# A change to a kernel

A Trainium2 kernel in raw Bass. Each change is traced through the code before it is run; then its result is given, and at the end why.

## The inputs

From the reference program:

~~~python
kernel_name = 'mk_flamingo_gated_d4_seqx_r4_5de89a'
~~~

The reference program's inputs, by name, type and shape:

~~~text
x: float32 [2, 1024, 256]
ctx_1024: float32 [2, 154, 256]
g_xattn: float32 [4]
g_ffn: float32 [4]
L0_xattn_Wq: float32 [256, 256]
L0_xattn_bq: float32 [256]
L0_xattn_Wks: float32 [256, 256]
L0_xattn_bks: float32 [256]
L0_xattn_Wvs: float32 [256, 256]
L0_xattn_bvs: float32 [256]
L0_xattn_Wkc: float32 [256, 256]
L0_xattn_bkc: float32 [256]
L0_xattn_Wvc: float32 [256, 256]
L0_xattn_bvc: float32 [256]
L0_xattn_Wo: float32 [256, 256]
L0_xattn_bo: float32 [256]
L0_ffn_Wg: float32 [256, 8]
L0_ffn_bg: float32 [8]
L0_ffn_W1: float32 [8, 256, 256]
L0_ffn_b1: float32 [8, 256]
L0_ffn_W2: float32 [8, 256, 256]
L0_ffn_b2: float32 [8, 256]
L1_xattn_ln_gamma: float32 [256]
L1_xattn_ln_beta: float32 [256]
L1_xattn_w_q: float32 [256, 1024]
L1_xattn_w_kv: float32 [256, 2048]
L1_xattn_w_out: float32 [1024, 256]
L1_xattn_b_out: float32 [256]
L1_xattn_gate: float32 [1]
L1_ffn_w_gate: float32 [16, 256]
L1_ffn_w1_e: float32 [16, 128, 256]
L1_ffn_w3_e: float32 [16, 128, 256]
L1_ffn_w2_e: float32 [16, 256, 128]
L1_ffn_w1_s: float32 [256, 256]
L1_ffn_w3_s: float32 [256, 256]
L1_ffn_w2_s: float32 [256, 256]
L2_xattn_Wq: float32 [256, 256]
L2_xattn_bq: float32 [256]
L2_xattn_Wk: float32 [256, 256]
L2_xattn_bk: float32 [256]
L2_xattn_Wv: float32 [256, 256]
L2_xattn_bv: float32 [256]
L2_xattn_Wp: float32 [256, 256]
L2_xattn_bp: float32 [256]
L2_ffn_wqkv: float32 [2, 256, 1536]
L2_ffn_q_scale: float32 [2, 64]
L2_ffn_k_scale: float32 [2, 64]
L2_ffn_wo: float32 [2, 512, 256]
L2_ffn_ln_g: float32 [2, 256]
L2_ffn_ln_b: float32 [2, 256]
L2_ffn_w1: float32 [2, 256, 1364]
L2_ffn_b1: float32 [2, 1364]
L2_ffn_w2: float32 [2, 682, 256]
L2_ffn_b2: float32 [2, 256]
L3_ffn_gate_w: float32 [1024, 256]
L3_ffn_up_w: float32 [1024, 256]
L3_ffn_down_w: float32 [256, 1024]
L3_ffn_s_in: float32 [1]
L3_ffn_s_in_down: float32 [1]
~~~

## The kernel

This version passes the check below. Parts that the changes do not touch are left out, as marked.

~~~python
from contextlib import ExitStack
from itertools import zip_longest
import numpy as np
import concourse.bass as bass
from concourse import mybir
F32 = mybir.dt.float32
BF16 = mybir.dt.bfloat16
I32 = mybir.dt.int32
F32R = mybir.dt.float32r
ALU = mybir.AluOpType
ACT = mybir.ActivationFunctionType
AX = mybir.AxisListType
P = 128
D = 256
C = D // P
B, S = 2, 1024
NTOK = B * S
T = NTOK // P
G = 4
GT = T // G
GN = NTOK // G
SC = 154
CT = [P, SC - P]
EPS = 1e-5
PASSES = [(0, 0), (0, 1), (1, 0)]
class Steps:
    def __init__(self, eng, sem):
        self.eng, self.sem, self.n = eng, sem, 0
# ... lines 29 to 31 left out
    def settle(self):
        if self.n:
            self.eng.wait_ge(self.sem, self.n)
class Net:
    def __init__(self, nc, ctx):
        self.nc, self.ctx = nc, ctx
        self.names = 0
        self.ended = []
    def sb(self, ctx, name, shape, dt=F32):
        self.names += 1
        return ctx.enter_context(self.nc.sbuf_tensor(f"{name}_{self.names}", shape, dt))
    def sem(self, ctx, name):
        self.names += 1
        s = self.nc.alloc_semaphore(f"{name}_{self.names}")
        ctx.callback(self.ended.append, s)
        return s
    def reclaim(self):
# ... lines 49 to 55 stand in the diff
        mv = net.sb(ctx, "mean_var", [P, T, 2])
        ve = net.sb(ctx, "var_eps", [P, T])
        sd = net.sb(ctx, "sd", [P, T])
        rs = net.sb(ctx, "rstd", [P, T])
        xn = keep if keep is not None else net.sb(ctx, "xn", [P, T, D])
        vec = net.sem(ctx, "ln_vec")
        var_ready = net.sem(ctx, "var_ready")
        sd_ready = net.sem(ctx, "sd_ready")
# ... lines 64 to 94 stand in the diff
                pe.wait_ge(xn_ready, GT * (g + 1))
                for c in range(C):
                    for i in range(GT):
                        ins = pe.transpose(net.ps[:, g * C + c, i * P:(i + 1) * P],
                                           xn[:, g * GT + i, c * P:(c + 1) * P], net.ident[:])
# ... lines 100 to 108 stand in the diff
                    dst = xT[:, c, g * GN:(g + 1) * GN]
                    if gain is None:
                        act.copy(dst, net.ps[:, g * C + c, :])
                    else:
                        act.activation(dst, net.ps[:, g * C + c, :], ACT.Identity,
                                       bias=shift[:, c:c + 1], scale=gain[:, c:c + 1])
def products(pe, out, lhsT, rhs, start, stop):
    for n, (a, b) in enumerate(PASSES):
        ins = pe.matmul(out, lhsT(a).bitcast(F32R), rhs(b).bitcast(F32R), start=start and n == 0,
                        stop=stop and n == len(PASSES) - 1, skip_group_check=True)
    return ins
def upper(v, dst, src):
    return v.tensor_copy(dst.bitcast(F32R), src)
def rest(engine, dst, src, up_part):
    return engine.tensor_tensor(dst.bitcast(F32R), src, up_part, ALU.subtract)
def feed_forward(net, xT, y, units, func, gate, down, value=None, gbias=None, vbias=None, select=None,
                 choice=None, init=None, scale=None):
    nc = net.nc
    U = len(units)
    N = G * U
# ... lines 129 to 132 left out
    with ExitStack() as ctx:
# ... lines 134 to 136 left out
        two = lambda name, shape: [net.sb(ctx, f"{name}_{part}", shape) for part in ("upper", "rest")]
# ... lines 138 to 140 left out
        xs = lambda part, c, g: x_parts[part][:, g % 2, c, :]
# ... lines 142 to 160 left out
        block = ctx.enter_context(nc.Block())
# ... lines 162 to 227 left out
        def _(pool):
            for i in range(N):
                pool.wait_ge(w_upper, i + 1)
                for (whole, upper_part), (_, part) in zip(to_split(0, i), to_split(1, i)):
                    ins = rest(pool, part, whole, upper_part)
                ins.then_inc(w_split, 1)
# ... lines 234 to 290 left out
def spread(ap, n):
    return ap.unsqueeze(len(ap.shape)).broadcast_to(list(ap.shape) + [n])
def route_top1(net, xT, wg, bg, rank, pickT, pickT32):
    nc = net.nc
    E = wg.shape[-1]
    with ExitStack() as ctx:
        mx = net.sb(ctx, "largest", [P, T])
# ... lines 298 to 306 left out
        block = ctx.enter_context(nc.Block())
# ... lines 308 to 337 left out
        def _(act):
            for g in range(G):
                act.wait_ge(taken, g + 1)
                act.copy(pickT[0:E, g * GN:(g + 1) * GN], pickT32[:, g * GN:(g + 1) * GN])
def route_top4(net, xT, wg, shareT):
    nc = net.nc
    E, GR = 16, 4
    with ExitStack() as ctx:
        sb = lambda name, shape, dt=F32: net.sb(ctx, name, shape, dt)
        sc = sb("scores", [P, T, E])
# ... lines 348 to 355 left out
        rest = sb("rest", [P, T, E])
        part = sb("part_bf16", [P, T, E], BF16)
# ... lines 358 to 364 left out
        block = ctx.enter_context(nc.Block())
# ... lines 366 to 379 left out
        def _(act):
            act.wait_ge(logits_done, 1)
            act.activation(sc[:], lg, ACT.Sigmoid).then_inc(scores_ready, 1)
            for g in range(G):
                act.wait_ge(turned, g + 1)
                act.copy(shareT[0:3 * E, g * GN:(g + 1) * GN], net.ps[0:3 * E, 1 + g, :])
# ... lines 386 to 446 left out
        block = ctx.enter_context(nc.Block())
# ... lines 448 to 458 left out
        def _(act):
            for k in range(G * chunks):
                g, c = divmod(k, chunks)
                act.wait_ge(turned, k + 1)
                act.copy(dst[:, c, g * GN:(g + 1) * GN], net.ps[:, k % 8, :]).then_inc(taken, 1)
# ... lines 464 to 466 left out
        projected = net.sem(ctx, "projected")
        added = net.sem(ctx, "added")
        block = ctx.enter_context(nc.Block())
# ... lines 470 to 481 left out
        def _(v):
            for k in range(T // 2):
                v.wait_ge(projected, k + 1)
                yk = y[:, 2 * k:2 * k + 2, :].rearrange("p t d -> p (t d)")
                v.scalar_tensor_tensor(yk, net.ps[:, k, :], scale, yk, ALU.mult, ALU.add)
def linear_attention(net, xT, x, w, cv, tg):
    nc = net.nc
    H, HD = 16, 16
    wq, wk, wv, wp = w("wq"), w("wk"), w("wv"), w("wp")
    combos = [(b, k) for b in range(B) for k in range(2)]
    with ExitStack() as outer:
        q = net.sb(outer, "q_tok", [P, T, D])
        qT = net.sb(outer, "qT", [P, C, NTOK])
# ... lines 495 to 529 left out
            def _(act):
                for n, (b, k) in enumerate(combos):
                    act.wait_ge(centred, n + 1)
                    act.activation(kt[0:CT[k], n, :], kt[0:CT[k], n, :], ACT.Exp).then_inc(exped, 1)
# ... lines 534 to 583 left out
            def _(act):
                for k in range(T // 2):
                    act.wait_ge(centred, k + 1)
                    act.activation(q[:, 2 * k:2 * k + 2, :], q[:, 2 * k:2 * k + 2, :], ACT.Exp).then_inc(exped, 1)
# ... lines 588 to 638 left out
QITEM = 1024
# ... lines 640 to 644 left out
        sb = lambda what, shape: net.sb(ctx, f"{name}_{what}", shape)
        self.sc8 = sb("sc8", [P, 4, n])
        self.inv = sb("inverse", [P, 2, n])
# ... lines 648 to 650 left out
        sem = lambda what: net.sem(ctx, f"{name}_{what}")
# ... lines 652 to 654 left out
        sc8, inv, magic = self.sc8[:, t % 4], self.inv[:, t % 2], self.magic[:]
# ... lines 656 to 659 left out
        step(v.tensor_reduce(sc8, src, AX.X, ALU.max, apply_absolute_value=True))
# ... lines 661 to 714 left out
    for _ in zip_longest(first, second):
        pass
def quantised_ffn(net, x, w, cv, tg):
    nc = net.nc
    I = 1024
    IC = I // P
    blocks = lambda ap: ap.rearrange("p (n b) -> p n b", b=BLK)
    with ExitStack() as outer:
# ... lines 723 to 729 left out
        half = lambda bank: net.ps[:, bank, :].bitcast(BF16)
        with ExitStack() as ctx:
            xn = net.sb(ctx, "xn", [P, T, D])
# ... lines 733 to 813 left out
        with ExitStack() as ctx:
# ... lines 815 to 827 left out
            y_taken = net.sem(ctx, "y_taken")
            vec = net.sem(ctx, "h_vec")
            block = ctx.enter_context(nc.Block())
            AHEAD, LAG = 3, 5
# ... lines 832 to 916 left out
def attend_pairs(net, name, groups, pairs, kts, keys, values, own_values, scale, wo, bias, y, factor,
# ... lines 918 to 922 left out
    N = len(units)
    per = 2 * pairs
    QB, SB, TB, OB, YB = 0, 1, 3, 5, 6
    LAG = 3
    NPB = LAG + 1
    tile = lambda u, j: u[0] * GT + u[2] * 2 + j
    with ExitStack() as ctx:
        qT = net.sb(ctx, "q_pair", [P, 2, GN]) if q_proj else None
        pb = net.sb(ctx, "probs", [P, NPB, 2, 2, n])
        pt = net.sb(ctx, "probsT", [P, 2, 2, 2, 2 * P])
        oT = net.sb(ctx, "oT", [P, pairs, GN])
        mx = net.sb(ctx, "row_max", [P, 2, 4])
        sm = net.sb(ctx, "row_sum", [P, NPB, 4])
        sem = lambda s: net.sem(ctx, f"{name}_{s}")
        q_made, q_ready, s_done, centred, exped = sem("q_made"), sem("q_ready"), sem("s"), sem("c"), sem("e")
        inv_ready, p_ready, t_done, pt0, pt1 = sem("inv"), sem("p"), sem("t"), sem("pt0"), sem("pt1")
        pv_done, o_taken, projected, y_taken, vec = sem("pv"), sem("o"), sem("y"), sem("yt"), sem("vec")
        block = ctx.enter_context(nc.Block())
# ... lines 941 to 1016 left out
        def _(act):
            def take_q(i):
                act.wait_ge(q_made, i // 2 + 1)
                if i >= 4:
                    act.wait_ge(s_done, 2 * (i - 2))
                act.copy(qT[:, units[i][1] % 2, :], net.ps[:, QB, :]).then_inc(q_ready, 1)
            if q_proj:
                take_q(0)
            for i in range(N + LAG + 1):
# ... lines 1026 to 1030 left out
                if LAG <= i < N + LAG:
                    k = i - LAG
                    act.wait_ge(t_done, k + 1)
                    if k >= 2:
                        act.wait_ge(pv_done, k - 1)
                    act.copy(pt[:, k % 2, 0].rearrange("p e n -> p (e n)"), net.ps[:, TB, :]).then_inc(pt0, 1)
                if i >= LAG + 1:
                    k = i - LAG - 1
                    g, hp, hf = units[k]
                    act.wait_ge(pv_done, k + 1)
                    if k % per == 0 and k > 0:
                        act.wait_ge(projected, k // per)
                    act.copy(oT[:, hp, hf * 256:(hf + 1) * 256], net.ps[:, OB, 0:256]).then_inc(o_taken, 1)
        @block.gpsimd
        def _(pool):
            for i in range(N):
                pool.wait_ge(inv_ready, i + 1)
                a = pb[:, i % NPB].rearrange("p j e n -> p (j e) n")
                pool.tensor_tensor(a, a, spread(sm[:, i % NPB, :], n), ALU.mult).then_inc(p_ready, 1)
        @block.vector
        def _(v):
            step = Steps(v, vec)
            def add_y(gi):
                v.wait_ge(projected, gi + 1)
                for k in range(2):
                    t = groups[gi] * GT + 2 * k
                    yk = y[:, t:t + 2, :].rearrange("p t d -> p (t d)")
                    ins = v.scalar_tensor_tensor(yk, net.ps[:, YB + k, :], factor, yk, ALU.mult, ALU.add)
                ins.then_inc(y_taken, 1)
            for i in range(N + LAG + 3):
                if i < N:
                    if i >= NPB:
                        v.wait_ge(t_done, i - NPB + 1)
                    for j in range(2):
                        s = net.ps[:, SB + j, 0:W].rearrange("p (e n) -> p e n", e=2)
                        m2 = mx[:, i % 2, 2 * j:2 * j + 2]
                        v.wait_ge(s_done, 2 * i + j + 1)
# ... lines 1068 to 1071 left out
                if 1 <= i < N + 1:
                    k = i - 1
                    v.wait_ge(exped, k + 1)
# ... lines 1075 to 1077 left out
                    v.reciprocal(sm[:, k % NPB, :], sm[:, k % NPB, :]).then_inc(inv_ready, 1)
                if LAG <= i < N + LAG:
                    k = i - LAG
                    m = kts[1]
                    v.wait_ge(t_done, k + 1)
                    if k >= 2:
                        v.wait_ge(pv_done, k - 1)
                    v.tensor_copy(pt[0:m, k % 2, 1].rearrange("p e n -> p (e n)"),
# ... lines 1086 to 1148 stand in the diff
    nc = net.nc
    with ExitStack() as ctx:
        turned = net.sem(ctx, "turned")
        block = ctx.enter_context(nc.Block())
        @block.tensor
        def _(pe):
            for g in range(G):
                for c in range(C):
                    for i in range(GT):
                        ins = pe.transpose(net.ps[:, g * C + c, i * P:(i + 1) * P],
                                           y[:, g * GT + i, c * P:(c + 1) * P], net.ident[:])
                    ins.then_inc(turned, 1)
        @block.vector
        def _(v):
            for b in range(B):
                v.memset(hT[:, 1, b * S:b * S + 1], 0.0)
            for g in range(G):
                n = min(GN, S - g % (G // B) * GN - 1)
                v.wait_ge(turned, g * C + 2)
                v.tensor_copy(hT[:, 1, g * GN + 1:g * GN + 1 + n], net.ps[:, g * C + 1, 0:n])
        @block.scalar
        def _(act):
            for g in range(G):
                act.wait_ge(turned, g * C + 1)
                act.copy(hT[:, 0, g * GN:(g + 1) * GN], net.ps[:, g * C, :])
def shifted_norm(net, y, hT, gain, shift):
# ... lines 1175 to 1177 left out
    with ExitStack() as ctx:
        st = net.sb(ctx, "stats", [P, T, 12])
        own = net.sb(ctx, "later_half", [P, T, 6])
        mv = net.sb(ctx, "mean_var", [P, T, 2])
        ve = net.sb(ctx, "var_eps", [P, T])
        sd = net.sb(ctx, "sd", [P, T])
# ... lines 1184 to 1186 left out
        xn = net.sb(ctx, "xn", [P, T, D])
# ... lines 1188 to 1190 left out
        var_ready = net.sem(ctx, "var_ready")
        sd_ready = net.sem(ctx, "sd_ready")
        mr_ready = net.sem(ctx, "mean_rstd_ready")
        returned = net.sem(ctx, "mean_rstd_moved")
        half_ready = [net.sem(ctx, f"half{c}_ready") for c in range(C)]
# ... lines 1196 to 1199 left out
        block = ctx.enter_context(nc.Block())
        flat = lambda ap: ap.rearrange("p t k -> p (t k)")
        order = [(c, g) for c in range(C) for g in range(G)]
        bank = lambda n: 1 + n % 7
# ... lines 1204 to 1281 left out
def local_heads(net, b, hT, w, tab, qT, kz, vv):
    nc = net.nc
    HD = LH * LD
    NB = 3
    with ExitStack() as ctx:
        sb = lambda name, shape: net.sb(ctx, name, shape)
# ... lines 1288 to 1291 left out
        sem = lambda s: net.sem(ctx, f"heads_{s}")
        qkv_done, squared, ss_ready, sd_ready, inv_ready = sem("qkv"), sem("sq"), sem("ss"), sem("sd"), sem("inv")
        parts, rotated, turned, q_out, k_out, v_out, vec, pl = (
            sem("parts"), sem("rot"), sem("turned"), sem("q_out"), sem("k_out"), sem("v_out"), sem("vec"), sem("pl"))
        block = ctx.enter_context(nc.Block())
# ... lines 1297 to 1391 left out
def local_attention(net, y, w):
    nc = net.nc
    HD = LH * LD
# ... lines 1395 to 1398 left out
        qT = net.sb(outer, "qT", [P, LH // 2, S])
        kz = net.sb(outer, "keys", [P, LH // 2, 2, P + S])
        vv = net.sb(outer, "values", [P, 1 + WIN, HD])
# ... lines 1402 to 1406 left out
            def _(pool):
                pool.memset(kz[:], 0.0)
                pool.memset(vv[:, 0, :], 0.0)
            @block.vector
            def _(v):
                for k in range(4):
                    v.tensor_tensor(tab[:, k], tab[:, k],
                                    w("gains")[:, k, :].unsqueeze(1).broadcast_to([P, WIN, LD]), ALU.mult)
            @block.scalar
            def _(act):
                for e in range(2):
                    act.copy(maskb[:, :, e, :], w("mask"))
# ... lines 1419 to 1441 left out
        def _(v):
            for t in range(T):
                v.scalar_tensor_tensor(x[:, t, :], y[:, t, :], factor, x[:, t, :], ALU.mult, ALU.add)
def joint_attention(net, xT, x, w, tg):
    nc = net.nc
    H, HD = 16, 16
    KEYS = S + SC
    KT = [P] * (S // P) + CT
    NK = len(KT)
# ... lines 1451 to 1455 left out
    wq, wks, wkc, wvs, wvc = w("wq"), w("wks"), w("wkc"), w("wvs"), w("wvc")
    with ExitStack() as outer:
# ... lines 1458 to 1464 left out
            rest = net.sb(ctx, "rest", [P, 3, 512])
            made, split0, rest_ready = net.sem(ctx, "made"), net.sem(ctx, "split0"), net.sem(ctx, "rest")
            part1, done, vec = net.sem(ctx, "part1"), net.sem(ctx, "split_done"), net.sem(ctx, "vec")
            v_made, v_taken, v_ones = net.sem(ctx, "v_made"), net.sem(ctx, "v_taken"), net.sem(ctx, "v_ones")
# ... lines 1469 to 1519 left out
            def _(pool):
                pool.memset(vt[:], 1.0).then_inc(v_ones, 1)
                for n, (_, _, _, _, out, m) in enumerate(items):
                    pool.wait_ge(rest_ready, n + 1)
                    pool.tensor_copy(out[:, 1, :], rest[:, n % 3, 0:m]).then_inc(part1, 1)
# ... lines 1525 to 1540 left out
        with ExitStack() as ctx:
# ... lines 1542 to 1544 left out
            pb = net.sb(ctx, "probs", [P, NPB, S])
# ... lines 1546 to 1557 left out
            XB, CB, STB, PVB = 0, 3, 4, 6
# ... lines 1559 to 1736 left out
        oT = net.sb(outer, "oT", [P, C, NTOK])
        turn(net, o, oT, C)
        project_add(net, oT, w("wo"), w("bo"), C, x, tg)
def view_of(memory, where):
    def view(name):
        at, shape = where[name]
# ... lines 1743 to 1749 left out
class Weights:
    def __init__(self, net, ctx, name):
        self.net = net
        dram, where = net.packs[name]
        memory = net.sb(ctx, name, [P, dram.shape[1]])
        self.landed = net.sem(ctx, f"{name}_landed")
        self.view = view_of(memory, where)
        with net.nc.Block() as block:
            @block.sync
            def _(sp):
                sp.dma_start(memory[:], dram).then_inc(self.landed, 16)
    def need(self):
        with self.net.nc.Block() as block:
            @block.sync
            def _(sp):
                sp.wait_ge(self.landed, 16)
    def __call__(self, name):
        return self.view(name)
def gated_layers(nc, x_in, packs, out):
    with ExitStack() as ctx:
        net = Net(nc, ctx)
        net.packs = packs
        net.ps = ctx.enter_context(nc.psum_tensor("psum", [P, 8, 512], F32))
# ... lines 1773 to 1779 stand in the diff
        stored = net.sem(ctx, "stored")
        with nc.Block() as block:
            @block.sync
            def _(sp):
                sp.dma_start(x[:], x_in).then_inc(x_in_done, 16)
        const = Weights(net, ctx, "const")
        net.ident, net.ones, net.ctxT, net.ctok = const("ident"), const("ones"), const("ctxT"), const("ctok")
        net.down, net.over, net.up, net.under = const("down"), const("over"), const("up"), const("under")
        with ExitStack() as st:
# ... lines 1789 to 1792 left out
                def _(sp):
                    sp.wait_ge(x_in_done, 16)
                @block.scalar
                def _(act):
                    act.activation(tg[:], const("gates"), ACT.Tanh).then_inc(gates_ready, 1)
                    act.copy(net.identb[:], net.ident)
                @block.vector
                def _(v):
                    v.wait_ge(gates_ready, 1)
                    v.tensor_tensor(cross_factor[:], tg[:, 1:2], tg[:, 8:9], ALU.mult)
            xT = net.sb(st, "xT", [P, C, NTOK])
            layer_norm(net, x, xT)
            w.need()
            joint_attention(net, xT, x, w, tg[:, 0:1])
        net.reclaim()
# ... lines 1808 to 1813 stand in the diff
                @block.gpsimd
                def _(pool):
                    pool.memset(sel[:], 0.0)
                    pool.memset(pickT[:], 0.0)
            layer_norm(net, x, xT)
# ... lines 1819 to 1821 left out
                def _(act):
                    act.copy(sel[0:8, 0:8, :], w("select"))
            route_top1(net, xT, w("wg"), w("bg"), w("rank"), pickT, pickT32)
            feed_forward(net, xT, x, [P] * 16, ACT.Gelu,
                         gate=lambda u, g: w("w1")[:, :, u // 2, (u % 2) * P:(u % 2 + 1) * P],
                         gbias=w("b1"), select=[sel[:, u // 2, :] for u in range(16)], choice=pickT,
                         down=lambda u, g: w("w2")[:, u // 2, u % 2, :],
# ... lines 1829 to 1851 stand in the diff
            w.need()
            with nc.Block() as block:
                @block.scalar
                def _(act):
                    act.copy(sel[0:48], w("select"))
# ... lines 1857 to 1862 left out
        with ExitStack() as st:
            w = Weights(net, st, "L2x")
            xT = net.sb(st, "xT", [P, C, NTOK])
# ... lines 1866 to 1880 left out
        with ExitStack() as st:
            w = Weights(net, st, "L3f")
            with ExitStack() as sub:
                xT = net.sb(sub, "xT", [P, C, NTOK])
# ... lines 1885 to 1892 left out
            def _(sp):
                sp.dma_start(out, x[:]).then_inc(stored, 16)
                sp.wait_ge(stored, 16)
def kc(w):
    return w.reshape(w.shape[0] // P, P, -1).transpose(1, 0, 2)
# ... lines 1898 to 1901 left out
        part = b[i * rows:(i + 1) * rows]
# ... lines 1903 to 1914 left out
def everywhere(v):
    return np.repeat(v.reshape(1, -1), P, axis=0)
def lay_out(i):
    st = {}
# ... lines 1919 to 1926 left out
    ctxT = ctx_.transpose(2, 0, 1).reshape(C, P, B * SC).transpose(1, 0, 2)
# ... lines 1928 to 1958 left out
def lay_out_1(i, st):
# ... lines 1960 to 1973 left out
    st["L3f"] = {
        "gate_w": i["L3_ffn_gate_w"].reshape(8, P, D).transpose(1, 0, 2),
        "up_w": i["L3_ffn_up_w"].reshape(8, P, D).transpose(1, 0, 2),
        "down_w": down.reshape(2, P, 1024).transpose(1, 0, 2),
    }
    st["L3x"] = {"none": np.zeros((P, 1), np.float32)}
def lay_out_2(i, st):
# ... lines 1981 to 1987 stand in the diff
    half = np.arange(0, 64, 2, dtype=np.float32)
    inv = (1.0 / np.float32(10000.0) ** (half / np.float32(64))).astype(np.float32)
    t = np.arange(S, dtype=np.float32)
    f = (t[:, None] * inv[None, :]).astype(np.float32).astype(np.float64)
# ... lines 1992 to 2036 left out
~~~

## The check

Each version is built for the chip and then run in the instruction-level simulator with its race detector on. The run must end, and the outputs must be finite and agree with the reference within bounds. A version can fail by a data race, a semaphore race, a deadlock, NaN or inf, wrong values, a read of memory that it has not written, or a refusal by the build. The simulator fills memory that was never written with NaN and refuses most reads of bytes that still belong to an earlier tile. The race detector takes semaphore waits and drains, with what follows from them, as order. Queue order serves between TensorE's matmuls and transposes, except in the row-tile case below; on another engine it does not order a compute instruction's write after an earlier compute instruction's read, whatever the distance. It also counts as data races, when nothing orders them, two engines on one PSUM bank and 32-partition quadrant, reads included; two matmuls from different row tiles of one tiling mode into one bank and quadrant; and two Pool instructions in which different Q7 cores both read or both write the same 16 partitions, the cores being counted from each operand's start partition. A wait on an engine's compute instruction covers its earlier compute instructions. Most reads of SBUF or PSUM bytes last written under another tensor's name are refused, padding included.

## Change 1, to the kernel above

~~~diff
--- before.py
+++ after.py
@@ -49,7 +49,7 @@
         self.nc.clear_and_free_semaphores(self.ended)
         self.nc.all_engine_barrier()
         self.ended = []
-def layer_norm(net, src, xT, twice=False, keep=None, gain=None, shift=None):
+def layer_norm(net, src, xT, again=False, keep=None, gain=None, shift=None, after=None):
     nc = net.nc
     with ExitStack() as ctx:
         st = net.sb(ctx, "stats", [P, T, 6])
@@ -64,31 +64,26 @@
         xn_ready = net.sem(ctx, "xn_ready")
         turned = net.sem(ctx, "turned")
         block = ctx.enter_context(nc.Block())
-        rounds = 2 if twice else 1
         @block.vector
         def _(v):
             step = Steps(v, vec)
-            for r in range(rounds):
-                a = src if r == 0 else xn
-                for t in range(T):
-                    step(v.bn_stats(st[:, t, :], a[:, t, :]))
-                step.settle()
-                for t in range(T):
-                    step(v.bn_aggr(mv[:, t, :], st[:, t, :]))
-                step.settle()
-                v.tensor_scalar(ve[:], mv[:, :, 1], EPS, None, ALU.add).then_inc(var_ready, 1)
-                v.wait_ge(sd_ready, r + 1)
-                step(v.reciprocal(rs[:], sd[:]))
-                step.settle()
-                for t in range(T):
-                    ins = v.tensor_scalar(xn[:, t, :], a[:, t, :], mv[:, t, 0:1], rs[:, t:t + 1],
-                                          ALU.subtract, ALU.mult)
-                    if r == rounds - 1:
-                        ins.then_inc(xn_ready, 1)
-                    else:
-                        step(ins)
-                if r < rounds - 1:
-                    step.settle()
+            for t in range(T):
+                step(v.bn_stats(st[:, t, :], src[:, t, :]))
+            step.settle()
+            for t in range(T):
+                step(v.bn_aggr(mv[:, t, :], st[:, t, :]))
+            step.settle()
+            if again:
+                ins = v.tensor_scalar(ve[:], mv[:, :, 1], 1.0 + EPS, EPS * EPS, ALU.mult, ALU.add)
+            else:
+                ins = v.tensor_scalar(ve[:], mv[:, :, 1], EPS, None, ALU.add)
+            ins.then_inc(var_ready, 1)
+            v.wait_ge(sd_ready, 1)
+            step(v.reciprocal(rs[:], sd[:]))
+            step.settle()
+            for t in range(T):
+                v.tensor_scalar(xn[:, t, :], src[:, t, :], mv[:, t, 0:1], rs[:, t:t + 1],
+                                ALU.subtract, ALU.mult).then_inc(xn_ready, 1)
         @block.tensor
         def _(pe):
             for g in range(G if xT is not None else 0):
@@ -100,9 +95,10 @@
                     ins.then_inc(turned, 1)
         @block.scalar
         def _(act):
-            for r in range(rounds):
-                act.wait_ge(var_ready, r + 1)
-                act.activation(sd[:], ve[:], ACT.Sqrt).then_inc(sd_ready, 1)
+            act.wait_ge(var_ready, 1)
+            act.activation(sd[:], ve[:], ACT.Sqrt).then_inc(sd_ready, 1)
+            if after is not None:
+                act.wait_ge(after.landed, 16)
             for g in range(G if xT is not None else 0):
                 for c in range(C):
                     act.wait_ge(turned, g * C + c + 1)
@@ -1086,63 +1082,361 @@
                                   net.ps[0:m, TB + 1, :]).then_inc(pt1, 1)
                 if i >= LAG + 3 and (i - LAG - 3) % per == per - 1:
                     add_y((i - LAG - 3) // per)
-def cross_attention(net, xT, x, w, factor):
+def three(pe, out, lhsT, rhs, start, stop):
+    for n, (a, b) in enumerate(PASSES):
+        ins = pe.matmul(out, lhsT[a].bitcast(F32R), rhs[b].bitcast(F32R), start=start and n == 0,
+                        stop=stop and n == len(PASSES) - 1, skip_group_check=True)
+    return ins
+def cross_attention(net, x, factor):
     nc = net.nc
-    HP = 8
+    HP, H, QUADS = 8, 16, 4
+    TAIL, SEG = SC - P, 32
+    two = lambda ctx, name, shape: [net.sb(ctx, f"{name}_{part}", shape) for part in ("upper", "rest")]
     with ExitStack() as outer:
-        kz = net.sb(outer, "keys", [P, HP, B, 2, SC])
-        vv = net.sb(outer, "values", [P, 2 * B, HP * P])
-        combos = [(b, k) for b in range(B) for k in range(2)]
+        xT = net.sb(outer, "xT", [P, C, NTOK])
+        kT = two(outer, "keys", [P, HP, B * SC])
+        vv = net.sb(outer, "values", [P, B, H * 64])
+        vz = net.sb(outer, "tail_values", [P, B, H, 64])
+        wq = two(outer, "wq", [P, C, H * 64])
+        wo = two(outer, "wo", [P, HP, D])
+        gbo = net.sb(outer, "gated_bias", [P, D])
+        xg = two(outer, "x_group", [P, 2, C, GN])
+        whole_x = lambda g: xT[:, :, g * GN:(g + 1) * GN]
         with ExitStack() as ctx:
-            cleared = net.sem(ctx, "cleared")
-            k_made = net.sem(ctx, "k_made")
-            k_taken = net.sem(ctx, "k_taken")
-            v_made = net.sem(ctx, "v_made")
-            v_taken = net.sem(ctx, "v_taken")
+            w = Weights(net, ctx, "L1x")
+            layer_norm(net, x, xT, again=True, gain=w("gain"), shift=w("shift"), after=w)
+            cx = two(ctx, "context", [P, C, B * SC])
+            ct = two(ctx, "context_tails", [P, C, B, 4, SEG])
+            wk = two(ctx, "wk", [P, C, H * 64])
+            wv = two(ctx, "wv", [P, C, H * 64])
+            sem = lambda s: net.sem(ctx, f"ckv_{s}")
+            ctx_upper, ctx_ready, tails_ready = sem("ctx_upper"), sem("ctx_ready"), sem("tails")
+            wk_upper, wk_ready, wv_upper, wv_ready = sem("wk_upper"), sem("wk_ready"), sem("wv_upper"), sem("wv_ready")
+            wq_upper, wo_upper, cleared, x_upper = sem("wq_upper"), sem("wo_upper"), sem("cleared"), sem("x_upper")
+            k_made, k_upper, k_taken, v_made, v_taken = sem("k_made"), sem("k_upper"), sem("k_taken"), sem("v_made"), sem("v_taken")
+            v_items = [(b, tail, half) for b in range(B) for tail in range(2) for half in range(2)]
             block = ctx.enter_context(nc.Block())
             @block.tensor
             def _(pe):
+                pe.wait_ge(ctx_ready, 1)
                 for hp in range(HP):
+                    if hp % 4 == 0:
+                        pe.wait_ge(wk_ready, hp // 4 + 1)
                     if hp >= 4:
                         pe.wait_ge(k_taken, hp - 3)
                     for c in range(C):
-                        ins = pe.matmul(net.ps[:, hp % 4, 0:B * SC], w("wk")[:, c, hp * P:(hp + 1) * P],
-                                        net.ctxT[:, c, :], start=c == 0, stop=c == C - 1)
+                        ins = three(pe, net.ps[:, hp % 4, 0:B * SC], [p[:, c, hp * P:(hp + 1) * P] for p in wk],
+                                    [p[:, c, :] for p in cx], c == 0, c == C - 1)
                     ins.then_inc(k_made, 1)
-                for n, (b, k) in enumerate(combos):
-                    m, lo = CT[k], b * SC + k * P
-                    if n >= 2:
-                        pe.wait_ge(v_taken, n - 1)
-                    for j in range(2):
-                        for c in range(C):
-                            ins = pe.matmul(net.ps[0:m, 4 + (n % 2) * 2 + j, :], net.ctxT[:, c, lo:lo + m],
-                                            w("wv")[:, c, j * 512:(j + 1) * 512], start=c == 0, stop=c == C - 1)
+                pe.wait_ge(tails_ready, 1)
+                pe.wait_ge(wv_ready, 2)
+                for n, (b, tail, half) in enumerate(v_items):
+                    if n >= 4:
+                        pe.wait_ge(v_taken, n - 3)
+                    for c in range(C):
+                        if tail:
+                            lhsT = [p[:, c, b].rearrange("p s n -> p (s n)") for p in ct]
+                        else:
+                            lhsT = [p[:, c, b * SC:b * SC + P] for p in cx]
+                        ins = three(pe, net.ps[:, 4 + n % 4, :], lhsT,
+                                    [p[:, c, half * 512:(half + 1) * 512] for p in wv], c == 0, c == C - 1)
                     ins.then_inc(v_made, 1)
+            @block.scalar
+            def _(act):
+                act.copy(cx[0][:].bitcast(F32R), net.ctxT).then_inc(ctx_upper, 1)
+                for i in range(2):
+                    s = slice(i * 512, (i + 1) * 512)
+                    act.copy(wk[0][:, :, s].bitcast(F32R), w("wk")[:, :, s]).then_inc(wk_upper, 1)
+                for i in range(2):
+                    s = slice(i * 512, (i + 1) * 512)
+                    act.copy(wv[0][:, :, s].bitcast(F32R), w("wv")[:, :, s]).then_inc(wv_upper, 1)
+                act.copy(wq[0][:].bitcast(F32R), w("wq")).then_inc(wq_upper, 1)
+                for hp in range(HP):
+                    act.wait_ge(k_made, hp + 1)
+                    act.copy(kT[0][:, hp, :].bitcast(F32R), net.ps[:, hp % 4, 0:B * SC]).then_inc(k_upper, 1)
+                act.copy(wo[0][:].bitcast(F32R), w("wo")).then_inc(wo_upper, 1)
             @block.gpsimd
             def _(pool):
-                pool.memset(kz[:], 0.0).then_inc(cleared, 1)
+                for part in ct:
+                    ins = pool.memset(part[:], 0.0)
+                ins.then_inc(cleared, 1)
+                pool.wait_ge(ctx_ready, 1)
+                pool.wait_ge(cleared, 1)
+                for part, src in zip(ct, cx):
+                    for c in range(C):
+                        ins = pool.tensor_copy(part[:, c, :, :, 0:TAIL].bitcast(F32R),
+                                               src[:, c, :].rearrange("p (b n) -> p b n", b=B)[:, :, P:SC]
+                                               .unsqueeze(2).broadcast_to([P, B, 4, TAIL]))
+                ins.then_inc(tails_ready, 1)
+                pool.memset(vz[:], 0.0).then_inc(cleared, 1)
+                pool.wait_ge(wv_upper, 2)
+                s = slice(512, 1024)
+                rest(pool, wv[1][:, :, s], w("wv")[:, :, s], wv[0][:, :, s]).then_inc(wv_ready, 1)
+                pool.tensor_scalar(gbo[:], w("bo"), factor, None, ALU.mult)
+                pool.wait_ge(wq_upper, 1)
+                rest(pool, wq[1][:], w("wq"), wq[0][:])
+                pool.wait_ge(wo_upper, 1)
+                rest(pool, wo[1][:], w("wo"), wo[0][:])
+            @block.vector
+            def _(v):
+                v.wait_ge(ctx_upper, 1)
+                rest(v, cx[1][:], net.ctxT, cx[0][:]).then_inc(ctx_ready, 1)
+                for i in range(2):
+                    s = slice(i * 512, (i + 1) * 512)
+                    v.wait_ge(wk_upper, i + 1)
+                    rest(v, wk[1][:, :, s], w("wk")[:, :, s], wk[0][:, :, s]).then_inc(wk_ready, 1)
+                s = slice(0, 512)
+                v.wait_ge(wv_upper, 1)
+                rest(v, wv[1][:, :, s], w("wv")[:, :, s], wv[0][:, :, s]).then_inc(wv_ready, 1)
+                upper(v, xg[0][:, 0], whole_x(0)).then_inc(x_upper, 1)
+                for hp in range(HP):
+                    v.wait_ge(k_upper, hp + 1)
+                    rest(v, kT[1][:, hp, :], net.ps[:, hp % 4, 0:B * SC], kT[0][:, hp, :]).then_inc(k_taken, 1)
+                v.wait_ge(x_upper, 1)
+                rest(v, xg[1][:, 0], whole_x(0), xg[0][:, 0])
+                v.wait_ge(cleared, 2)
+                for n, (b, tail, half) in enumerate(v_items):
+                    v.wait_ge(v_made, n + 1)
+                    src = net.ps[:, 4 + n % 4, :]
+                    if not tail:
+                        ins = v.tensor_copy(vv[:, b, half * 512:(half + 1) * 512], src)
+                    else:
+                        for i in range(4):
+                            r = slice(SEG * i, SEG * i + SEG)
+                            mine = lambda ap: ap.rearrange("p (q i) d -> p i q d", i=4)[:, i]
+                            ins = v.tensor_copy(mine(vz[r, b, half * 8:half * 8 + 8, :]),
+                                                mine(src[r].rearrange("p (h d) -> p h d", d=64)))
+                    ins.then_inc(v_taken, 1)
+        with ExitStack() as ctx:
+            NE, NPB = 3, 2
+            U = G * QUADS
+            N = U * GT
+            SLOT, TB, TAILB, OB, QB = 0, 4, 5, 6, 7
+            ex = net.sb(ctx, "exps", [P, NE, 4, SC])
+            pb = net.sb(ctx, "probs", [P, NPB, 4 * (P + SEG)])
+            pT = net.sb(ctx, "probsT", [P, 2, 4, GN])
+            tT = net.sb(ctx, "tailsT", [P, 2, GN])
+            qT = two(ctx, "q_pair", [P, 2, 2, GN])
+            oT = two(ctx, "oT", [P, HP, GN])
+            mn = net.sb(ctx, "row_least", [P, 2, 2, 2])
+            sm = net.sb(ctx, "row_sum", [P, NE, 4])
+            sem = lambda s: net.sem(ctx, f"cross_{s}")
+            x_upper, x_ready, q_made, q_upper, q_ready = sem("x_upper"), sem("x_ready"), sem("q_made"), sem("q_upper"), sem("q_ready")
+            cleared, s_done, least, exped, inv_ready, p_ready = (
+                sem("cleared"), sem("s_done"), sem("least"), sem("exped"), sem("inv"), sem("p_ready"))
+            t_done, t_taken, tails_taken, pv_done, o_upper, o_taken = (
+                sem("t_done"), sem("t_taken"), sem("tails_taken"), sem("pv_done"), sem("o_upper"), sem("o_taken"))
+            projected, y_taken, biased = sem("projected"), sem("y_taken"), sem("biased")
+            block = ctx.enter_context(nc.Block())
+            group = lambda u: u // QUADS
+            last_of_group = lambda u: u >= 0 and u % QUADS == QUADS - 1
+            y_due = lambda u: u >= 2 and last_of_group(u - 2)
+            y_items = lambda u: sum(2 for k in range(u) if y_due(k))
+            @block.tensor
+            def _(pe):
+                def project_q(u, a):
+                    i, g, hp = 2 * u + a, group(u), (u % QUADS) * 2 + a
+                    if i >= 1:
+                        pe.wait_ge(q_ready, i)
+                    if g >= 1 and u % QUADS == 0 and a == 0:
+                        pe.wait_ge(x_ready, g)
+                    for c in range(C):
+                        ins = three(pe, net.ps[:, QB, :], [p[:, c, hp * P:(hp + 1) * P] for p in wq],
+                                    [p[:, g % 2, c, :] for p in xg], c == 0, c == C - 1)
+                    ins.then_inc(q_made, 1)
+                def scores(n):
+                    u, j = divmod(n, GT)
+                    b, s = group(u) // 2, n % 2
+                    if n >= 2:
+                        pe.wait_ge(exped, n - 1)
+                    for a in range(2):
+                        hp = (u % QUADS) * 2 + a
+                        if j == 0:
+                            pe.wait_ge(q_ready, 2 * u + a + 1)
+                        for m, (i, k) in enumerate(PASSES):
+                            for e in range(2):
+                                r = slice(64 * e, 64 * e + 64)
+                                ins = pe.matmul(net.ps[:, SLOT + 2 * s + e, a * SC:(a + 1) * SC],
+                                                qT[i][r, u % 2, a, j * P:(j + 1) * P].bitcast(F32R),
+                                                kT[k][r, hp, b * SC:(b + 1) * SC].bitcast(F32R),
+                                                start=m == 0 and a == 0, stop=m == 2, skip_group_check=True)
+                                if a == 1 and m == 2:
+                                    ins.then_inc(s_done, 1)
+                def turn_probs(n):
+                    u, j = divmod(n, GT)
+                    pe.wait_ge(p_ready, n + 1)
+                    if n >= 1:
+                        pe.wait_ge(t_taken, n)
+                    if j == 0 and u >= 1:
+                        pe.wait_ge(tails_taken, u)
+                    for h in range(4):
+                        pe.transpose(net.ps[:, TB, h * P:(h + 1) * P], pb[:, n % NPB, h * P:(h + 1) * P], net.ident[:])
+                    pe.transpose(net.ps[:, TAILB, j * P:(j + 1) * P], pb[:, n % NPB, 4 * P:], net.ident[:])\
+                        .then_inc(t_done, 1)
+                def weighted(u, a):
+                    i, b = 2 * u + a, group(u) // 2
+                    pe.wait_ge(t_taken, GT * (u + 1))
+                    pe.wait_ge(tails_taken, u + 1)
+                    if i >= 1:
+                        pe.wait_ge(o_taken, i)
+                    if y_items(u + 1):
+                        pe.wait_ge(y_taken, y_items(u + 1))
+                    for e in range(2):
+                        h = (u % QUADS) * 4 + 2 * a + e
+                        pe.matmul(net.ps[64 * e:64 * e + 64, OB, :], vv[:, b, h * 64:(h + 1) * 64],
+                                  pT[:, u % 2, 2 * a + e, :], start=True, stop=False)
+                    for e in range(2):
+                        h = (u % QUADS) * 4 + 2 * a + e
+                        ins = pe.matmul(net.ps[64 * e:64 * e + 64, OB, :], vz[:, b, h, :], tT[:, u % 2, :],
+                                        start=False, stop=True)
+                    ins.then_inc(pv_done, 1)
+                def project_out(u, k):
+                    i = y_items(u) + k
+                    pe.wait_ge(o_taken, 2 * (u - 1))
+                    if i >= 1:
+                        pe.wait_ge(y_taken, i)
+                    for m in range(2):
+                        j = 2 * k + m
+                        for hp in range(HP):
+                            ins = three(pe, net.ps[:, OB, m * D:(m + 1) * D],
+                                        [p[:, hp, j * P:(j + 1) * P] for p in oT], [p[:, hp, :] for p in wo],
+                                        hp == 0 and m == 0, hp == HP - 1)
+                    ins.then_inc(projected, 1)
+                pe.wait_ge(cleared, 1)
+                for a in range(2):
+                    project_q(0, a)
+                for n in range(N + 2 * GT):
+                    u, j = divmod(n, GT)
+                    if n < N:
+                        scores(n)
+                    if j % 2 == 0 and u + 1 < U:
+                        project_q(u + 1, j // 2)
+                    if j < 2 and y_due(u):
+                        project_out(u, j)
+                    if 2 <= n < N + 2:
+                        turn_probs(n - 2)
+                    if j >= 2 and 1 <= u <= U:
+                        weighted(u - 1, j - 2)
             @block.scalar
             def _(act):
+                def take_q(u, a):
+                    i = 2 * u + a
+                    act.wait_ge(q_made, i + 1)
+                    if u >= 2:
+                        act.wait_ge(s_done, 2 * GT * (u - 1))
+                    act.activation(qT[0][:, u % 2, a, :].bitcast(F32R), net.ps[:, QB, :], ACT.Copy, scale=-0.125)\
+                        .then_inc(q_upper, 1)
+                def exps(n):
+                    s = n % 2
+                    act.wait_ge(least, n + 1)
+                    if n >= NE:
+                        act.wait_ge(p_ready, n - NE + 1)
+                    for h in range(4):
+                        a, e = divmod(h, 2)
+                        ins = act.activation(ex[:, n % NE, h, :], net.ps[:, SLOT + 2 * s + e, a * SC:(a + 1) * SC],
+                                             ACT.Exp, bias=mn[:, s, e, a:a + 1], scale=-1.0,
+                                             accum_out=sm[:, n % NE, h:h + 1])
+                    ins.then_inc(exped, 1)
+                def take_o(u, a):
+                    i = 2 * u + a
+                    act.wait_ge(pv_done, i + 1)
+                    if u % QUADS == 0 and a == 0 and u > 0:
+                        act.wait_ge(projected, y_items(u + 2))
+                    act.copy(oT[0][:, (u % QUADS) * 2 + a, :].bitcast(F32R), net.ps[:, OB, :]).then_inc(o_upper, 1)
                 act.wait_ge(cleared, 1)
-                for hp in range(HP):
-                    act.wait_ge(k_made, hp + 1)
-                    for e in range(2):
-                        r = slice(64 * e, 64 * e + 64)
-                        ins = act.copy(kz[r, hp, :, e, :],
-                                       net.ps[r, hp % 4, 0:B * SC].rearrange("p (b n) -> p b n", b=B))
-                    ins.then_inc(k_taken, 1)
+                for a in range(2):
+                    take_q(0, a)
+                for n in range(N + 2 * GT):
+                    u, j = divmod(n, GT)
+                    if j == 3 and 1 <= u <= U:
+                        take_o(u - 1, 0)
+                    if j == 0 and 2 <= u <= U + 1:
+                        take_o(u - 2, 1)
+                    if n < N:
+                        exps(n)
+                    if j % 2 == 0 and u + 1 < U:
+                        take_q(u + 1, j // 2)
+            @block.gpsimd
+            def _(pool):
+                pool.memset(pb[:], 0.0).then_inc(cleared, 1)
+                for n in range(N):
+                    g, k = divmod(n, GT * QUADS)
+                    pool.wait_ge(inv_ready, n + 1)
+                    if n >= NPB:
+                        pool.wait_ge(t_done, n - NPB + 1)
+                    main = pb[:, n % NPB, 0:4 * P].rearrange("p (h n) -> p h n", h=4)
+                    tail = pb[:, n % NPB, 4 * P:].rearrange("p (h n) -> p h n", h=4)[:, :, 0:TAIL]
+                    pool.tensor_tensor(main, ex[:, n % NE, :, 0:P], spread(sm[:, n % NE, :], P), ALU.mult)
+                    pool.tensor_tensor(tail, ex[:, n % NE, :, P:SC], spread(sm[:, n % NE, :], TAIL), ALU.mult)\
+                        .then_inc(p_ready, 1)
+                    if k == 1:
+                        xs = x[:, g * GT:(g + 1) * GT, :]
+                        pool.tensor_tensor(xs, xs, gbo[:].unsqueeze(1).broadcast_to([P, GT, D]), ALU.add)\
+                            .then_inc(biased, 1)
+                    if k == 8 and g + 1 < G:
+                        if g >= 1:
+                            pool.wait_ge(q_made, 2 * QUADS * g)
+                        pool.wait_ge(x_upper, g + 1)
+                        rest(pool, xg[1][:, (g + 1) % 2], whole_x(g + 1), xg[0][:, (g + 1) % 2]).then_inc(x_ready, 1)
             @block.vector
             def _(v):
-                for n, (b, k) in enumerate(combos):
-                    m = CT[k]
-                    v.wait_ge(v_made, n + 1)
-                    v.tensor_copy(vv[0:m, n, :], net.ps[0:m, 4 + (n % 2) * 2:6 + (n % 2) * 2, :]
-                                  .rearrange("p a n -> p (a n)")).then_inc(v_taken, 1)
-        attend_pairs(net, "cross", list(range(G)), HP, CT,
-                     keys=lambda g, hp, t: kz[:, hp, g // 2],
-                     values=lambda g, hp, t, k, e: vv[0:CT[k], 2 * (g // 2) + k, (2 * hp + e) * 64:(2 * hp + e + 1) * 64],
-                     own_values=False, scale=64.0 ** -0.5, wo=w("wo"), bias=w("bo"), y=x, factor=factor,
-                     q_proj=(lambda c, hp: w("wq")[:, c, hp * P:(hp + 1) * P], xT))
+                def largest(n):
+                    s = n % 2
+                    v.wait_ge(s_done, 2 * (n + 1))
+                    if n >= 2:
+                        v.wait_ge(exped, n - 1)
+                    v.tensor_reduce(mn[:, s], net.ps[:, SLOT + 2 * s:SLOT + 2 * s + 2, 0:2 * SC]
+                                    .rearrange("p e (a n) -> p e a n", n=SC), AX.X, ALU.min).then_inc(least, 1)
+                def invert(n):
+                    v.wait_ge(exped, n + 1)
+                    v.reciprocal(sm[:, n % NE, :], sm[:, n % NE, :]).then_inc(inv_ready, 1)
+                def take_turned(n):
+                    u, j = divmod(n, GT)
+                    v.wait_ge(t_done, n + 1)
+                    if u >= 2 and j == 0:
+                        v.wait_ge(pv_done, 2 * (u - 1))
+                    v.tensor_copy(pT[:, u % 2, :, j * P:(j + 1) * P],
+                                  net.ps[:, TB, :].rearrange("p (h n) -> p h n", h=4)).then_inc(t_taken, 1)
+                    if j == GT - 1:
+                        v.tensor_copy(tT[:, u % 2, :], net.ps[:, TAILB, :]).then_inc(tails_taken, 1)
+                def rest_q(u, a):
+                    v.wait_ge(q_upper, 2 * u + a + 1)
+                    v.scalar_tensor_tensor(qT[1][:, u % 2, a, :].bitcast(F32R), net.ps[:, QB, :], -0.125,
+                                           qT[0][:, u % 2, a, :], ALU.mult, ALU.subtract).then_inc(q_ready, 1)
+                def rest_o(u, a):
+                    v.wait_ge(o_upper, 2 * u + a + 1)
+                    k = (u % QUADS) * 2 + a
+                    rest(v, oT[1][:, k, :], net.ps[:, OB, :], oT[0][:, k, :]).then_inc(o_taken, 1)
+                def add_y(u, k):
+                    g = group(u - 2)
+                    v.wait_ge(projected, y_items(u) + k + 1)
+                    v.wait_ge(biased, g + 1)
+                    t = g * GT + 2 * k
+                    xs = x[:, t:t + 2, :].rearrange("p t d -> p (t d)")
+                    v.scalar_tensor_tensor(xs, net.ps[:, OB, :], factor, xs, ALU.mult, ALU.add).then_inc(y_taken, 1)
+                for a in range(2):
+                    rest_q(0, a)
+                for n in range(N + 2 * GT):
+                    u, j = divmod(n, GT)
+                    if n < N:
+                        largest(n)
+                    if 1 <= n <= N:
+                        invert(n - 1)
+                    if j % 2 == 1 and u + 1 < U:
+                        rest_q(u + 1, j // 2)
+                    if j == 3 and 1 <= u <= U:
+                        rest_o(u - 1, 0)
+                    if j == 0 and 2 <= u <= U + 1:
+                        rest_o(u - 2, 1)
+                    if 2 <= n < N + 2:
+                        take_turned(n - 2)
+                    if j < 2 and y_due(u):
+                        add_y(u, j)
+                    if j == 2 and u % QUADS == 1 and group(u) + 1 < G:
+                        g = group(u) + 1
+                        if g >= 2:
+                            v.wait_ge(q_made, 2 * QUADS * (g - 1))
+                        upper(v, xg[0][:, g % 2], whole_x(g)).then_inc(x_upper, 1)
 LH, LD = 8, 64
 WIN = S // P
 def turn_shifted(net, y, hT):
@@ -1773,7 +2067,6 @@
         x = net.sb(ctx, "x_tok", [P, T, D])
         tg = net.sb(ctx, "tanh_gates", [P, 9])
         cross_factor = net.sb(ctx, "cross_factor", [P, 1])
-        sel = net.sb(ctx, "selectors", [P, 16, P], BF16)
         net.identb = net.sb(ctx, "identity_bf16", [P, P], BF16)
         x_in_done = net.sem(ctx, "x_landed")
         gates_ready = net.sem(ctx, "gates_ready")
@@ -1808,6 +2101,7 @@
         with ExitStack() as st:
             w = Weights(net, st, "L0f")
             xT = net.sb(st, "xT", [P, C, NTOK])
+            sel = net.sb(st, "selectors", [P, 16, P], BF16)
             pickT = net.sb(st, "pickT", [P, NTOK], BF16)
             pickT32 = net.sb(st, "pickT32", [8, NTOK])
             with nc.Block() as block:
@@ -1829,23 +2123,17 @@
                          init=lambda g, j: (pickT32[:, (g * GT + j) * P:(g * GT + j + 1) * P], w("b2")),
                          scale=tg[:, 4:5])
         net.reclaim()
-        with ExitStack() as st:
-            w = Weights(net, st, "L1x")
-            xT = net.sb(st, "xT", [P, C, NTOK])
-            with ExitStack() as ln:
-                xn = net.sb(ln, "xn", [P, T, D])
-                layer_norm(net, x, None, keep=xn)
-                w.need()
-                layer_norm(net, xn, xT, gain=w("gain"), shift=w("shift"))
-            cross_attention(net, xT, x, w, cross_factor[:])
+        cross_attention(net, x, cross_factor[:])
         net.reclaim()
         with ExitStack() as st:
             w = Weights(net, st, "L1f")
             xT = net.sb(st, "xT", [P, C, NTOK])
+            sel = net.sb(st, "selectors", [P, 16, P], BF16)
             shareT = net.sb(st, "shareT", [P, NTOK], BF16)
             with nc.Block() as block:
                 @block.gpsimd
                 def _(pool):
+                    pool.memset(sel[:], 0.0)
                     pool.memset(shareT[:], 0.0)
             layer_norm(net, x, xT)
             route_top4(net, xT, const("L1_wg"), shareT)
@@ -1981,7 +2269,7 @@
     wkv = i["L1_xattn_w_kv"]
     st["L1x"] = {
         "wq": kc(i["L1_xattn_w_q"]), "wk": kc(wkv[:, :1024]), "wv": kc(wkv[:, 1024:]),
-        "wo": kc(i["L1_xattn_w_out"]), "bo": i["L1_xattn_b_out"].reshape(1, D),
+        "wo": kc(i["L1_xattn_w_out"]), "bo": everywhere(i["L1_xattn_b_out"]),
         "gain": columns(i["L1_xattn_ln_gamma"]), "shift": columns(i["L1_xattn_ln_beta"]),
     }
 def rotation():
~~~

### Trace

**Step 1, hunks in order.**
- `layer_norm`: `twice` becomes `again`. There is one round with a folded variance, and ACT may wait on `after.landed`. Touches `ve`, `sd`, `xn`, `xn_ready`.
- `cross_attention` is rewritten. The first block uses banks 0-3 (keys) and 4-7 (values). The second uses banks 0-3 (scores), 4 (`TB`), 5 (`TAILB`), 6 (`OB`), 7 (`QB`), with about 20 semaphores.
- `sel`, 4096 bytes, leaves the outer scope, is allocated in L0f and L1f, and gets a memset in L1f.
- The caller loses the two-pass norm, and `bo` is now repeated on all partitions.

**Step 2, norm.** A second norm over (x-m)/sqrt(v+e) gives (x-m)/sqrt(v+e(v+e)), which is v(1+e)+e². The code has `1.0 + EPS, EPS * EPS`, so it matches. `rs` and `mv` are read after `settle`. ACT reads gain and shift only after `act.wait_ge(after.landed, 16)`. The removed `w.need()` is replaced by that wait plus the block end.

**Step 3, space.** Outer bytes: xT 16384, kT 19712, vv 8192, vz 8192, wq 16384, wo 16384, gbo 1024, xg 16384, total 102656. First context: pack 33808, cx 4928, ct 4096, wk and wv 32768, total 75600. Second context: ex 7392, pb 5120, pT 16384, tT 4096, qT 16384, oT 32768, mn and sm 80, total 82224. With x at 16384, tanh gates 36, the factor 4 and the bf16 identity 256, the second stands at 201560. The Trainium skill's SBUF page gives about 208 KiB usable, so about 11,300 bytes remain for the `const` pack. Its layout is left out, so the total cannot be formed.

**Step 4, first block.** Keys: hp 0 writes bank 0, ACT reads it after `k_made` 1, and DVE after `k_upper` 1. PE returns at hp 4 after `k_taken` 1, and at hp 7 after 4. Values: item 4 waits `v_taken` 1, item 7 waits 4. `wv_ready` gets one increment from DVE and one from Pool, and PE waits for 2, the full total. Pool's copies into `ct` wait for `cleared` 1. DVE writes `vz` after `cleared` 2. The `ct` padding is zeroed with an F32 memset and read as F32R; the Trainium skill does not say whether a builder objects, and zero needs no rounding.

**Step 5, do the tails line up?** `ct` repeats 26 context columns four times in 32-wide segments, so the value product has the same rows at 0, 32, 64 and 96. `mine(...)` keeps rows 32i for heads with h % 4 = i. The probability tail is four slots of 32 with slot 2a+e, and head (u%4)*4+2a+e has that remainder. Padding in `pb` comes from the memset. It is ordered before Pool's n=0 write through `cleared`, ACT, `exped` and `inv_ready`. The layout holds.

**Step 6, scores.** n=0 writes banks 0 and 1, n=1 banks 2 and 3, and n=2 waits `exped` 1. Row tile e always goes to bank `SLOT + 2*s + e`, so two row tiles never share a bank. The start flag is set only at a=0, m=0; the a=1 columns then find clear bits and overwrite, as the PSUM page describes. The sign is consistent: q is scaled by -0.125, the minimum is taken, and exp uses scale -1 with that bias. `mn`, `ex` and `sm` are reused behind `exped` n-1 and `p_ready` n-2.

**Step 7, q and x groups.** `project_q` item i waits `q_ready` i, and DVE is the last reader of bank 7. At u=2 `take_q` waits `s_done` 8, both halves of n=0..3. DVE writes group 2 into `xg[0]` after `q_made` 8, and Pool writes its rest at g=1 after `q_made` 8. PE at group 1 waits `x_ready` 1, supplied by Pool at n=8 after DVE's n=6 `upper`. No cycle appears here.

**Step 8, transposes.** `turn_probs(n)` waits `t_taken` n for bank 4. Bank 5 is reopened at j=0 behind `tails_taken` u. `take_turned(8)` writes slot 0 after `pv_done` 2, the last use by u=0. These close.

**Step 9, who shares bank 6?** Writers are `weighted` and `project_out`; readers are ACT `take_o`, DVE `rest_o` and DVE `add_y`. `y_due(u)` holds for u = 5, 9, 13, 17. PE order in trip u=5:
- n=20: `project_out(5, 0)`
- n=21: `project_out(5, 1)`, waiting `y_taken` 1
- n=22: `weighted(4, 0)`

Does `weighted(4, 0)` wait for the second `add_y`, that is `y_taken` 2? Its lines are `if y_items(u + 1): pe.wait_ge(y_taken, y_items(u + 1))` with u = 4. `y_items(5)` sums over k in 0..4, and k=5 is not in it. The result is 0, so there is no wait. `take_o(4, 0)`, by contrast, uses `y_items(u + 2)` = 2.

**Step 10, does another wait cover it?** DVE in iteration n=21 goes: `largest(21)`, `invert(20)`, `rest_q(6, 0)`, `take_turned(19)`, then `add_y(5, 1)`. The waits PE has passed by `weighted(4, 0)`:
- `t_taken` 20 and `tails_taken` 5: from `take_turned(19)`, just before `add_y(5, 1)`.
- `o_taken` 8: `rest_o(3, 1)`, iteration 20.
- `scores(22)`: `exped` 21, which rests on `least` 21.
- `project_q(6, 1)`: `q_ready` 13, from `rest_q(6, 0)`, before `add_y`.
- `turn_probs(20)`: `p_ready` 21, resting on `inv_ready` 21 from `invert(20)`, also before it.

None reaches past `take_turned(19)`. So `add_y(5, 1)`, reading `net.ps[:, OB, :]`, and the `start=True` matmul of `weighted(4, 0)` into the same bank and quadrants are unordered. At the next boundary, `weighted(8, 0)` waits for `y_items(9)` = 2 where 4 are due, so the gap repeats at u=9 and u=13.

**Step 11, remaining places.** `project_out` itself waits `o_taken` 8 and the earlier y item. `oT` is overwritten only after `projected` 2. Pool's bias add precedes `add_y` through `biased`. `sel` in L1f is cleared in a block before ACT's copy.

**Step 12, weighing.** The missing order follows from the wait counts on any schedule. A tight space total and the F32R memset are possible earlier refusals, but no printed line shows either. The forecast is a data race on PSUM bank 6 between VectorE's read of the second output projection and TensorE's next weighted values.

Verdict before the run: it fails with a data race (chance of passing: 5 in 100).

### Result

The version failed with a data race.

~~~text
PsumBankConflict: PSUM bank conflict (core 0): PE WRITE(psum) and the earlier DVE READ(psum) both use PSUM bank 6, partitions 0-31, and nothing orders them: the earlier instruction is DVE instruction #1352 and engine PE is only synchronized with DVE instructions through #1351.
Prior Instruction I-15659 : DVE TensorScalarPtr wait:S[cross_biased_195]>=1 out=[dt.float32@x_tok_1_set+512:[[4096, 128], [1, 512]]] in=[dt.float32@psum_set+3072:[[4096, 128], [1, 512]], dt.float32@cross_factor_3_set:[[1, 128], [1, 1]], dt.float32@x_tok_1_set+512:[[4096, 128], [1, 512]]] op0=AluOpType.mult reverse0=False op1=AluOpType.add reverse1=False apply_transpose=False is_tensor_scalar_addr=False is_scalar_tensor_tensor=True is_tensor_tensor_scan=False negate_second_output=False  update:S[cross_y_taken_194]++1
Current Instruction I-13164 :  PE Matmult wait:S[cross_o_taken_192]>=8 out=[dt.float32@psum_set+3072:[[4096, 64], [1, 512]]] in=[dt.float32@probsT_168_set:[[4096, 128], [1, 512]], dt.float32@values_120_set:[[2048, 128], [1, 64]]] start_tensor_calc=True stop_tensor_calc=False tile_size=(128, 64) tile_position=(0, 0) 
~~~

## Trying a fix

Steps 9 and 10 found it: the VectorE read through #1352 is `add_y(5, 1)` on `x_tok` at +512, and the PE write waiting `cross_o_taken` 8 is `weighted(4, 0)`, synchronized only through #1351. The repair must count the current trip's two y items: `y_items(u + 2)`.

~~~diff
--- before.py
+++ after.py
@@ -1280,6 +1280,6 @@
                     if i >= 1:
                         pe.wait_ge(o_taken, i)
-                    if y_items(u + 1):
-                        pe.wait_ge(y_taken, y_items(u + 1))
+                    if y_items(u + 2):
+                        pe.wait_ge(y_taken, y_items(u + 2))
                     for e in range(2):
                         h = (u % QUADS) * 4 + 2 * a + e
~~~

`weighted(4, 0)` now waits for `y_taken` 2, and units 8 and 12 for 4 and 6. No cycle arises: at n=21 `add_y(5, 1)` needs only `projected` 2, an old `biased` count and `turn_probs(19)`, all issued before `weighted(4, 0)` at n=22. No space is added. Code after the stopping point, the `sel` move and the final values stay untested, a moderate risk. Chance of passing: 86 in 100.

The patched version passed the check.

The run bears out the cause; the patched version was not run on a chip. The patch cures the fault: it gives up only the unsafe overlap of `weighted` with `add_y` and keeps the whole change. "needs only `projected` 2, an old `biased` count and `turn_probs(19)`" is too narrow: earlier DVE lines at n=21 also need `s_done` 44, `exped` 21 and `q_upper` 13, none from `weighted(4, 0)`.

## Why change 1 failed

The check's rule that two engines on one PSUM bank and quadrant need an order, reads included, decides the case. Before the change `OB` was bank 5 and `YB + k` banks 6 and 7, so values and projections shared none.

On a chip, the Trainium skill's PSUM page says, overlapping accesses raise `PSUM_COLLISION` and corrupt reads; the `start=True` matmul can also overwrite the projection before it is added.

The trace in hindsight. The forecast before the run was right, and by the right cause: steps 9 and 10 decided it, and they hold. Step 3 rested on the left-out `const` layout and reached no total. The results settle two doubts of step 12: the build refused neither the space nor the F32 memset read as F32R. The repeats at u=9 and u=13 are not named by the message but follow from the counts: `y_items(9)` is 2 where 4 are due and `y_items(13)` is 4 where 6 are due.

To carry over. When a software pipeline shares one PSUM bank between stages that run at different lags, evaluate each wait's count helper at the trip where the stages meet, and check that the waits, directly or through other waits, order the next write after every other engine's last use of the same quadrants of the bank.
